# A change to a kernel

A Trainium2 kernel in raw Bass. Each change is traced through the code before it is run; then its result is given, and at the end why.

## The inputs

From the reference program:

~~~python
kernel_name = 'mk_conv_seq_d2_conv_nhwc512_r4_d6e3ec'
~~~

The reference program's inputs, by name, type and shape:

~~~text
x: float32 [8, 32, 32, 128]
L0_conv_ln_scale: float32 [128]
L0_conv_ln_bias: float32 [128]
L0_conv_w_qkv: float32 [128, 384]
L0_conv_b_qkv: float32 [384]
L0_conv_w_out: float32 [128, 128]
L0_conv_b_out: float32 [128]
L1_conv_Win: float32 [128, 128]
L1_conv_b_in: float32 [128]
L1_conv_Wq: float32 [128, 128]
L1_conv_Wk: float32 [128, 128]
L1_conv_Wv: float32 [128, 128]
L1_conv_g1: float32 [128]
L1_conv_be1: float32 [128]
L1_conv_g2: float32 [128]
L1_conv_be2: float32 [128]
L1_conv_Wf1: float32 [128, 256]
L1_conv_bf1: float32 [256]
L1_conv_Wf2: float32 [256, 128]
L1_conv_bf2: float32 [128]
L1_conv_Wout: float32 [128, 128]
L1_conv_bout: float32 [128]
~~~

## The kernel

This version passes the check below. Parts that the changes do not touch are left out, as marked.

~~~python
import concourse.bass as bass
from concourse import mybir
from collections import namedtuple
from contextlib import ExitStack
P = 128
IMAGES, SIDE, C = 8, 32, 128
T = SIDE * SIDE
TILES = T // P
HALF = 512
HEADS, HD = 8, 16
PAIRS = HEADS // 2
PARTS = 3
ROWS1 = PARTS * 2 * HD
MROW = PARTS * HD
STEPS = PAIRS * TILES
POOL = 4
GRID = SIDE // POOL
POS = GRID * GRID
TOPK = 16
FF = 2 * C
# ... lines 21 to 25 left out
AT_XN, AT_XN_SECOND = (6, 10), (8, 10)
AT_Q, AT_K, AT_V, AT_TOKX = (17, 19), (21, 23), (25, 29), (32, 37)
AT_BOUND, AT_FLAG = 28, 30
After = namedtuple("After", "tok norm1 t q1 pk sc rt rb sel s2 exp2 e2 pt tok2 norm2 tt2 t2 ff gelu wout out")
USUAL = After(tok=3, norm1=8, t=12, q1=13, pk=15, sc=(18, 19, 20, 21), rt=22, rb=23, sel=26, s2=27, exp2=28, e2=28, pt=30,
              tok2=31, norm2=34, tt2=33, t2=37, ff=(39, 39), gelu=39, wout=40, out=(41, 43))
# ... lines 32 to 37 stand in the diff
    k, m = ENDING.wout - STEPS, ENDING.tok + 1
    return before[:k] + last[:m] + before[k:] + last[m:]
def plan(n):
    return ENDING if n >= IMAGES - 2 else USUAL
def one_by_one(n):
# ... lines 43 to 49 stand in the diff
FIRST_STEPS = 18
def a_turns():
    turns = {}
    for g in range(STEPS * (IMAGES + 1)):
        for n in range(1, IMAGES):
            for use, steps in (("xn", xn_steps(n)), ("q", AT_Q), ("k", AT_K), ("v", AT_V), ("tokx", AT_TOKX),
                               ("bound", (AT_BOUND,)), ("flag", (AT_FLAG,))):
                for i, s in enumerate(steps):
# ... lines 58 to 64 stand in the diff
            *((at.ff[f], K_FF + 2 * f, 2) for f in range(2)), (at.wout, K_OUT, 2))
def b_turns():
# ... lines 67 to 73 stand in the diff
                    used[k % 2] += 1
    return turns
def two_layers(nc, x, ln_scale, ln_bias, w_qkv, b_qkv, w_out, b_out, Win, b_in, Wq, Wk, Wv, g1, be1, g2, be2,
               Wf1, bf1, Wf2, bf2, Wout, bout, out):
    fp32, f32r, bf16, i32 = mybir.dt.float32, mybir.dt.float32r, mybir.dt.bfloat16, mybir.dt.int32
    ALU = mybir.AluOpType
    ACT = mybir.ActivationFunctionType
    AX = mybir.AxisListType
    nc.disable_value_cache = True
    a_turn_of, b_turn_of = a_turns(), b_turns()
    x_v = x.rearrange("n (t a) w c -> n (a w) t c", t=TILES)
    out_v = out.rearrange("n (t a) w c -> n (a w) t c", t=TILES)
    with ExitStack() as ctx:
        def sb(name, shape, dt=fp32):
            return ctx.enter_context(nc.sbuf_tensor(name, shape, dt))
        def sem(name):
            return ctx.enter_context(nc.semaphore(name))
        wqkv_s, wo_s, win_s = sb("wqkv_s", [P, 3 * C]), sb("wo_s", [P, C]), sb("win_s", [P, C])
        wq1_s, wkv1_s, wf1_s = sb("wq1_s", [P, C]), sb("wkv1_s", [P, 2 * C]), sb("wf1_s", [P, FF])
        wk3 = sb("wk3", [P, PAIRS, PARTS, 2 * HD])
        wf2_s, wout_s = sb("wf2_s", [P, 2, C]), sb("wout_s", [P, C])
        cols = sb("cols", [P, 12])
# ... lines 96 to 100 left out
        w2o = sb("w2o", [P, 2, C])
        tok_bias, out_bias = sb("tok_bias", [P, C]), sb("out_bias", [P, C])
        win_sum, all_ones = sb("win_sum", [P, C]), sb("all_ones", [P, P])
        ident = sb("ident", [P, P])
        head_mask = sb("head_mask", [P, HEADS])
        below = sb("below", [POS, POS])
        iota_i, iota_f = sb("iota_i", [POS, TOPK], i32), sb("iota_f", [POS, TOPK])
        ones_row = sb("ones_row", [1, POS])
# ... lines 109 to 114 stand in the diff
        qh, ql, kh, kl = (sb(n, [P, T], f32r) for n in ("qh", "ql", "kh", "kl"))
        v_new = sb("v_new", [P, TILES, C])
        Qs = sb("Qs", [P, PAIRS, T], f32r)
        Ks = sb("Ks", [P, PAIRS, T], f32r)
        Va = sb("Va", [P, TILES, HEADS, 32])
        Pr = sb("Pr", [P, 3, 2, T])
        mx, mneg = sb("mx", [P, HEADS * TILES]), sb("mneg", [HEADS * TILES, P], f32r)
        OT, On, rden = sb("OT", [P, 16, 32]), sb("On", [P, 2, HALF]), sb("rden", [P, 16])
        attnT = sb("attnT", [P, T])
        tok, tT, q1T = sb("tok", [P, TILES, C]), sb("tT", [P, T]), sb("q1T", [P, T])
        hT, that = sb("hT", [P, 2, T]), sb("that", [P, TILES, C])
        st1, ln1 = sb("st1", [P, TILES, 6]), sb("ln1", [P, 8, TILES])
        pooled, pkv = sb("pooled", [P, POS]), sb("pkv", [POS, 2 * C])
        q1h, q1l = sb("q1h", [P, T], f32r), sb("q1l", [P, T], f32r)
# ... lines 129 to 136 stand in the diff
        bd_k, bd_v = sb("bd_k", [P, HEADS, TOPK]), sb("bd_v", [P, HEADS, HD])
# ... lines 138 to 143 stand in the diff
        S = ctx.enter_context(nc.psum_tensor("S", [P, 2, T], fp32))
        O = ctx.enter_context(nc.psum_tensor("O", [P, HALF], fp32))
        A = ctx.enter_context(nc.psum_tensor("A", [P, HALF], fp32))
        BC = [ctx.enter_context(nc.psum_tensor(f"BC{i}", [P, HALF], fp32)) for i in range(2)]
        qkv_in, fold_in, weights_in = sem("qkv_in"), sem("fold_in"), sem("weights_in")
        first_filled = sem("first_filled")
        first_act, first_dve = sem("first_act"), sem("first_dve")
        first_steps = sem("first_steps")
        consts = sem("consts")
        vsetup = sem("vsetup")
        folded = sem("folded")
        fold_copied, fold_added = sem("fold_copied"), sem("fold_added")
        half_xn = sem("half_xn")
        first_hi = sem("first_hi")
        x_in = sem("x_in")
        a_filled, a_drained = sem("a_filled"), sem("a_drained")
        b_filled = [sem("b_filled"), sem("c_filled")]
        b_drained = [sem("b_drained"), sem("c_drained")]
        ln0_ready, xn_ready, that_ready = sem("ln0_ready"), sem("xn_ready"), sem("that_ready")
        before_done = sem("before_done")
        att_done = sem("att_done")
        after_done = sem("after_done")
        squares_first, squares_ready = sem("squares_first"), sem("squares_ready")
        tokx_moved = sem("tokx_moved")
        means_ready = sem("means_ready")
        va_ready = sem("va_ready")
        stack_in = [sem(f"stack_in{j}") for j in range(PAIRS)]
        mrow_in = sem("mrow_in")
        max_filled, max_drained, mneg_ready, max_turned = sem("max_filled"), sem("max_drained"), sem("mneg_ready"), sem("max_turned")
        tile_copied = sem("tile_copied")
        scores_ready, probs_ready, pv_done = sem("scores_ready"), sem("probs_ready"), sem("pv_done")
        o_turned, on_ready, attn_in = sem("o_turned"), sem("on_ready"), [sem("attn_in0"), sem("attn_in1")]
        e2_exp, e2_ready, gelu_ready = sem("e2_exp"), sem("e2_ready"), sem("gelu_ready")
# ... lines 177 to 182 stand in the diff
        QKV_DMAS, FOLD_DMAS, WEIGHT_DMAS = 6, 8, 10 + PARTS
        STACK1_DMAS = PAIRS * PARTS
        ATTN_DMAS = 4
        FIRST_FLAG, FIRST_DVE = 8, 10
        FIRST = [A, O, BC[0], BC[1], S[:, 0, 0:HALF], S[:, 0, HALF:T], S[:, 1, 0:HALF], S[:, 1, HALF:T]]
        def a_after(n, use, i):
# ... lines 189 to 194 stand in the diff
            return t[:, 4 * h:4 * h + 4, :]
        def flat4(t, h):
            return tiles4(t, h).rearrange("p a c -> p (a c)")
        def wait_for_flag(eng, n):
            if n == 0:
                eng.wait_ge(first_dve, FIRST_FLAG)
            else:
                eng.wait_ge(a_drained, a_after(n, "flag", 0))
        block = ctx.enter_context(nc.Block())
        @block.sync
        def _(sp):
            def load_x(n):
                if n > 0:
                    sp.wait_ge(xn_ready, n)
                sp.dma_start(X[:, :, :], x_v[n]).then_inc(x_in, 16)
            def stack(n, j):
                if n > 0:
                    sp.wait_ge(scores_ready, 2 * STEPS * (n - 1) + 2 * TILES * (j + 1))
                for a in range(2):
                    d = 64 * a + MROW
                    sp.dma_start(Qs[d:d + 1, j, :].bitcast(fp32), no_maximum).then_inc(stack_in[j], 16)
                if n > 0:
                    sp.wait_ge(a_drained, a_after(n, "q", 1))
# ... lines 218 to 233 left out
            def row_maximum(n):
                sp.wait_ge(mneg_ready, n + 1)
# ... lines 236 to 239 left out
            def stack1(n):
                for part, q in enumerate((q1h, q1h, q1l)):
                    if part == 0:
                        sp.wait_ge(q1h_ready, n + 1)
                    if part == 2:
                        sp.wait_ge(q1l_ready, n + 1)
                    for j in range(PAIRS):
                        r = 2 * HD * j
                        sp.dma_start(Q1s[2 * HD * part:2 * HD * (part + 1), j, :].bitcast(fp32), q[r:r + 2 * HD, :].bitcast(fp32))\
                            .then_inc(q1_stacked, 16)
            def attn_out(n, j):
                if j == 0 and n > 0:
                    for h in range(2):
                        sp.wait_ge(b_drained[h], b_after(n - 1, K_TOK + h))
                sp.wait_ge(on_ready, PAIRS * n + j + 1)
                for a in range(2):
                    for c in range(2):
                        r, d = 32 * (2 * a + c), HD * (2 * j + a)
# ... lines 258 to 264 stand in the diff
            for group, loads in (
                    (qkv_in, ((LNS, col(ln_scale, 0)), (LNB, col(ln_bias, 0)), (wqkv_s[:, :], w_qkv), (BQ, col(b_qkv, 0)),
                              (BK, col(b_qkv, C)), (rows[:, 0, :], b_qkv[2 * C:3 * C].partition_broadcast(P)))),
                    (fold_in, ((wo_s[:, :], w_out), (wf2_s[:, :, :], Wf2.rearrange("(a p) c -> p a c", a=2)),
                               (win_s[:, :], Win), (wout_s[:, :], Wout), (BO, col(b_out, 0)), (BF2, col(bf2, 0)),
                               (rows[:, 1, :], b_in.partition_broadcast(P)), (rows[:, 2, :], bout.partition_broadcast(P))))):
                for dst, src in loads:
                    sp.dma_start(dst, src).then_inc(group, 16)
            sp.wait_ge(vsetup, 1)
            def key_ones(j):
                for a in range(2):
                    r = 64 * a + MROW
                    sp.dma_start(Ks[r:r + 1, j, :].bitcast(fp32), k_ones[:, :]).then_inc(stack_in[j], 16)
# ... lines 278 to 288 left out
            def image(n):
# ... lines 290 to 293 left out
                wait_for_flag(sp, n)
                sp.sem_inc(sp_passed, 1)
                with sp.If(sp.value_load(flag[0:1, 0:1], min_val=0, max_val=HEADS) > 0):
                    row_maximum(n)
                with sp.Else():
                    sp.sem_inc(mrow_in, 16 * HEADS)
# ... lines 300 to 302 left out
                if n > 0:
                    stack1(n - 1)
# ... lines 305 to 307 left out
                if n + 1 < IMAGES:
                    stack(n + 1, 0)
                attn_out(n, 2)
                if n + 1 < IMAGES:
                    stack(n + 1, 1)
            for n in range(IMAGES):
# ... lines 314 to 320 stand in the diff
        def _(pool):
            def wait(signal, value):
                pool.wait_ge(signal, value)
                pool.sem_inc(pool_passed, 1)
            def step(n, ins):
                ins.then_inc(consts, 1)
                pool.wait_ge(consts, n)
            step(1, pool.memset(ident[:, :], 0.0))
            step(2, pool.affine_select(out=ident[:, :], in_=ident[:, :], compare_op=ALU.not_equal, fill=1.0, base=0,
                                       pattern=[[-1, P]], channel_multiplier=1))
            step(3, pool.memset(head_mask[:, :], 1.0))
            step(4, pool.affine_select(out=head_mask[:, :], in_=head_mask[:, :], compare_op=ALU.is_ge, fill=0.0, base=0,
                                       pattern=[[-HD, HEADS]], channel_multiplier=1))
            step(5, pool.affine_select(out=head_mask[:, :], in_=head_mask[:, :], compare_op=ALU.is_ge, fill=0.0,
                                       base=HD - 1, pattern=[[HD, HEADS]], channel_multiplier=-1))
# ... lines 336 to 345 stand in the diff
                    wait(first_filled, 2)
                else:
                    wait(a_filled, a_after(n - 1, "xn", 1))
                ln = ln0[n % 2]
                for t in range(TILES):
                    ins = pool.tensor_scalar(xn[:, t, :], X[:, t, :], ln[:, 0, t:t + 1], ln[:, 1, t:t + 1],
                                             ALU.subtract, ALU.mult)
                ins.then_inc(xn_ready, 1)
            def place_v(n, j):
                if n == 0:
                    wait(first_dve, 6)
                else:
                    wait(a_drained, a_after(n, "v", 1))
# ... lines 359 to 362 left out
            def means_share(n):
# ... lines 364 to 367 left out
                for t in range(TILES):
                    ins = pool.tensor_scalar(tokx_new[:, t, :], win_sum[:, :], ln0[n % 2][:, 0, t:t + 1], None, ALU.mult)
                ins.then_inc(means_ready, 1)
            def square(n):
                wait(a_drained, a_after(n, "k", 1))
                for i, part in enumerate((qh, kh)):
                    ins = pool.tensor_tensor(squares[:, i, :], part[:, :].bitcast(fp32), part[:, :].bitcast(fp32), ALU.mult)
                ins.then_inc(squares_ready, 1)
            def q1_rest(n):
                wait(q1h_ready, n + 1)
                if n > 0:
                    wait(q1_stacked, 16 * STACK1_DMAS * n)
                pool.tensor_tensor(q1l[:, :], q1T[:, :], q1h[:, :].bitcast(fp32), ALU.subtract).then_inc(q1l_ready, 1)
# ... lines 381 to 383 left out
            def image(n):
                if n > 0:
                    place_v(n, 3)
                    wait(b_drained[1], b_after(n - 1, K_TOK + 1))
                    wait(a_drained, a_after(n, "tokx", 1))
# ... lines 389 to 396 left out
                if n > 0:
                    q1_rest(n - 1)
                if n == 0:
                    square(1)
                if n + 2 < IMAGES:
                    normalise(n + 2)
                if 0 < n < IMAGES - 1:
                    square(n + 1)
                if n + 1 < IMAGES:
                    for j in range(3):
# ... lines 407 to 413 stand in the diff
                if b_turn_of[n, k] > 0:
                    pe.wait_ge(b_drained[k % 2], b_turn_of[n, k])
                return BC[k % 2], b_filled[k % 2]
            def b_ready(n, k):
                pe.wait_ge(b_drained[k % 2], b_after(n, k))
            def a_turn(n, use, i):
                if a_turn_of[n, use, i] > 0:
                    pe.wait_ge(a_drained, a_turn_of[n, use, i])
            def sums_of_squares(bank, filled):
                for i in range(2):
                    for h in range(2):
                        r = 32 * (2 * i + h)
                        mm = pe.matmul(bank[r:r + 32, :], head_mask_b[:, :], squares[:, i, h * HALF:(h + 1) * HALF],
                                       start=True, stop=True)
                mm.then_inc(filled, 1)
            def before_tasks(n, s):
                if s in xn_steps(n):
# ... lines 431 to 433 left out
                    for t in range(4):
                        mm = pe.transpose(A[:, t * P:(t + 1) * P], xn[:, 4 * h + t, :], ident[:, :])
                    mm.then_inc(a_filled, 1)
# ... lines 437 to 473 left out
            def scores(n, s, c):
# ... lines 475 to 480 left out
                for a in range(2):
                    head = slice(64 * a, 64 * a + MROW + 1)
                    mm = pe.matmul(S[:, c, a * HALF:(a + 1) * HALF], Ks[head, j, kb * P:(kb + 1) * P],
                                   Qs[head, j, c * HALF:(c + 1) * HALF], start=True, stop=True)
                mm.then_inc(scores_ready, 1)
            def weighted(n, s):
# ... lines 487 to 492 left out
                for a in range(2):
                    for c in range(2):
                        r = 32 * (2 * a + c)
                        mm = pe.matmul(O[r:r + 32, :], Va[:, kb, 2 * j + a, :], Pr[:, (STEPS * n + s) % 3, c, a * HALF:(a + 1) * HALF],
                                       start=(kb == 0), stop=(kb == TILES - 1))
                mm.then_inc(pv_done, 1)
            def turn4(bank, filled, src, h):
                for t in range(4):
                    mm = pe.transpose(bank[:, t * P:(t + 1) * P], src[:, 4 * h + t, :], ident[:, :])
                mm.then_inc(filled, 1)
            def by_token(bank, filled, pairs, h):
                for t in range(4):
                    c = (4 * h + t) * P
                    for i, (lhs, w) in enumerate(pairs):
                        mm = pe.matmul(bank[:, t * P:(t + 1) * P], lhs[:, c:c + P], w, start=(i == 0),
                                       stop=(i == len(pairs) - 1))
                mm.then_inc(filled, 1)
            def after_tasks(n, s):
                at = plan(n)
                if s == at.tok:
                    for side in range(2):
                        pe.wait_ge(attn_in[side], 16 * ATTN_DMAS * (PAIRS // 2) * (n + 1))
                    for h in range(2):
                        by_token(*b_turn(n, K_TOK + h), [(attnT, wow[:, :])], h)
                if s == at.t:
                    for h in range(2):
                        pe.wait_ge(that_ready, 4 * n + 1 + h)
                        turn4(*b_turn(n, K_T + h), that, h)
                if s == at.q1:
                    for h in range(2):
                        b_ready(n, K_T + h)
                        bank, filled = b_turn(n, K_Q1 + h)
                        pe.matmul(bank[:, :], wq1_s[:, :], half(tT, h), start=True, stop=True).then_inc(filled, 1)
# ... lines 526 to 538 stand in the diff
                        b_ready(n, K_PK)
                        pe.wait_ge(q1_stacked, 16 * STACK1_DMAS * (n + 1))
                    for h in range(2):
                        bank, filled = b_turn(n, K_SC + 2 * j + h)
# ... lines 543 to 549 stand in the diff
                if s == at.rb:
                    b_ready(n, K_RT)
                    bank, filled = b_turn(n, K_RB)
                    pe.matmul(bank[0:POS, 0:POS], ones_row[:, :], red[:, :], start=True, stop=True).then_inc(filled, 1)
                if s == at.sel:
                    pe.wait_ge(hot_ready, n + 1)
                    bank, filled = b_turn(n, K_SELK)
                    pe.matmul(bank[:, 0:TOPK], pkv[:, 0:C], hot[:, 0, :], start=True, stop=True).then_inc(filled, 1)
                    bank, filled = b_turn(n, K_SELV)
                    pe.matmul(bank[:, 0:C], hot[:, :, :].rearrange("p a b -> p (a b)"), pkv[:, C:2 * C],
                              start=True, stop=True).then_inc(filled, 1)
# ... lines 561 to 566 left out
                if s == at.pt:
                    for h in range(2):
                        pe.wait_ge(e2_ready, 2 * n + 1 + h)
                        turn4(*b_turn(n, K_PT + h), E2[:, :, :].rearrange("p (t h) k -> p t (h k)", t=TILES), h)
                if s == at.tok2:
                    for h in range(2):
                        b_ready(n, K_PT + h)
                        by_token(*b_turn(n, K_TOK2 + h), [(E2T, bd_v[:, :, :].rearrange("p a b -> p (a b)"))], h)
                if s == at.tt2:
# ... lines 576 to 586 stand in the diff
                        b_ready(n, K_T2 + h)
# ... lines 588 to 594 stand in the diff
                            c = (4 * h + t) * P
# ... lines 596 to 608 stand in the diff
            pe.wait_ge(consts, 2)
            for _ in range(WAKE):
                pe.matmul(FIRST[4][:, 0:P], ident[:, :], ident[:, :], start=True, stop=True)
            for h in range(2):
                pe.wait_ge(xn_ready if h else half_xn, 1)
                turn4(FIRST[6 + h], first_filled, xn, h)
# ... lines 615 to 623 left out
            pe.transpose(BC[0][:, 2 * P:3 * P], wf2_s[:, 1, :], ident[:, :]).then_inc(folded, 1)
# ... lines 625 to 629 left out
            pe.matmul(BC[1][:, 2 * C:3 * C], wT[:, 2, :], wout_s[:, :], start=True, stop=True).then_inc(folded, 1)
# ... lines 631 to 683 left out
        def _(act):
            def drain_b(n, k):
                act.wait_ge(b_filled[k % 2], b_after(n, k))
                return BC[k % 2], b_drained[k % 2]
# ... lines 688 to 693 left out
            def before_tasks(n, s):
                if s in xn_steps(n):
# ... lines 696 to 698 left out
                    act.activation(half(xnT, h), A[:, :], ACT.Identity, bias=LNB, scale=LNS).then_inc(a_drained, 1)
            def after_tasks(n, s):
                at = plan(n)
                if s in (at.t, at.t2):
                    g, be, k0 = (G1, BE1, K_T) if s == at.t else (G2, BE2, K_T2)
                    for h in range(2):
                        bank, drained = drain_b(n, k0 + h)
                        act.activation(half(tT, h), bank[:, :], ACT.Identity, bias=be, scale=g).then_inc(drained, 1)
                if s == at.q1:
                    if n > 0:
                        act.wait_ge(q1_stacked, 16 * STACK1_DMAS * n)
                    for h in range(2):
                        bank, drained = drain_b(n, K_Q1 + h)
                        act.activation(half(q1T, h), bank[:, :], ACT.Copy).then_inc(drained, 1)
                if s in (at.pt, at.tt2):
                    dst, k0 = {at.pt: (E2T, K_PT), at.tt2: (tok2T, K_TT2)}[s]
                    if s == at.tt2 and n > 0:
                        act.wait_ge(out_done, 2 * 16 * n)
                    for h in range(2):
                        bank, drained = drain_b(n, k0 + h)
                        act.activation(half(dst, h), bank[:, :], ACT.Copy).then_inc(drained, 1)
                if s == at.exp2:
                    for h in range(2):
# ... lines 722 to 728 stand in the diff
                        act.activation(hT[:, f, :], hT[:, f, :], ACT.Gelu).then_inc(gelu_ready, 1)
            act.wait_ge(fold_in, 16 * FOLD_DMAS)
            act.wait_ge(consts, 2)
            act.activation(vecB[:, 0, :], ident[:, :], ACT.Identity, bias=BO, scale=0.0)
            act.activation(vecB[:, 1, :], ident[:, :], ACT.Identity, bias=BF2, scale=0.0).then_inc(fold_copied, 1)
            act.wait_ge(qkv_in, 16 * QKV_DMAS)
            for h in range(2):
                act.wait_ge(first_filled, 1 + h)
                act.activation(half(xnT, h), FIRST[6 + h][:, :], ACT.Identity, bias=LNB, scale=LNS)
                act.activation(half(xhT, h), FIRST[6 + h][:, :], ACT.Copy).then_inc(first_act, 1)
# ... lines 739 to 743 left out
            act.activation(wT[:, :, :].rearrange("p a c -> p (a c)"), BC[0][:, 0:3 * P], ACT.Copy).then_inc(fold_copied, 1)
            for i, part in enumerate((qh, kh)):
                if i == 1:
                    act.wait_ge(folded, 2)
                    act.activation(wow[:, :], BC[1][:, 0:C], ACT.Copy)
                    act.activation(w2o[:, :, :].rearrange("p a c -> p (a c)"), BC[1][:, C:3 * C], ACT.Copy).then_inc(fold_copied, 1)
# ... lines 750 to 769 left out
        def _(dve):
            def step(own, ins):
                ins.then_inc(own[0], 1)
                own[2] += 1
                dve.wait_ge(own[0], own[1] + own[2])
            def drain_a(n, use, i):
                dve.wait_ge(a_filled, a_after(n, use, i))
            def drain_b(n, k):
                dve.wait_ge(b_filled[k % 2], b_after(n, k))
                return BC[k % 2], b_drained[k % 2]
# ... lines 780 to 884 left out
            def normal_form(own, src, n, k):
# ... lines 886 to 889 left out
                for t in range(TILES):
                    ins = dve.tensor_scalar(that[:, t, :], src[:, t, :], ln1[:, 0, t:t + 1], ln1[:, 1, t:t + 1],
# ... lines 892 to 894 left out
            def after_tasks(n, s):
                at = plan(n)
                own = own_after
                if s == at.tok:
                    dve.wait_ge(tokx_moved, n + 1)
                    for h in range(2):
                        bank, drained = drain_b(n, K_TOK + h)
                        dve.tensor_tensor(flat4(tok, h), bank[:, :], flat4(tokx, h), ALU.add).then_inc(drained, 1)
                        dve.wait_ge(drained, b_after(n, K_TOK + h))
# ... lines 904 to 906 left out
                if s == at.norm1:
                    normal_form(own, tok, n - 1, K_T2)
                if s == at.t:
                    for h in range(2):
                        dve.wait_ge(b_drained[h], b_after(n, K_T + h))
                        fields = pooled[:, POS // 2 * h:POS // 2 * (h + 1)]
                        step(own, dve.tensor_reduce(fields.rearrange("p (y x) -> p y x", x=GRID),
                                                    half(tT, h).rearrange("p (y a x b) -> p y x a b", y=GRID // 2, a=POOL, x=GRID),
                                                    AX.XY, ALU.add))
                        dve.tensor_scalar(fields, fields, 1.0 / POOL ** 2, None, ALU.mult).then_inc(pooled_ready, 1)
# ... lines 917 to 926 stand in the diff
                        for a in range(2):
                            ins = dve.tensor_scalar(K1s[rows1, :, a, :], part[rows1, :, :].bitcast(fp32),
                                                    pair_mask[rows1, a:a + 1], None, ALU.mult)
                        return ins
                    low = slice(2 * HD, 4 * HD)
                    step(own, dve.tensor_copy(k1h[:, :, :], keys))
                    dve.tensor_tensor(k1l[low, :, :], keys[low, :, :], k1h[low, :, :].bitcast(fp32), ALU.subtract)
                    step(own, place(slice(0, ROWS1), k1h))
# ... lines 935 to 941 stand in the diff
                        k = K_SC + 2 * j + h
                        bank, drained = drain_b(n, k)
                        ins = dve.tensor_reduce(r8[:, 2 * j + h:2 * j + h + 1], bank[:, :], AX.X, ALU.max)
                        if k < K_RT - 1:
                            ins.then_inc(drained, 1)
                    if j == PAIRS - 1:
                        step(own, ins)
                        dve.tensor_reduce(r1[:, :], r8[:, :], AX.X, ALU.max).then_inc(b_drained[1], 1)
                if s == at.rt:
                    bank, drained = drain_b(n, K_RT)
                    step(own, dve.tensor_copy(rrow[:, :], bank[0:1, 0:P]))
                    dve.tensor_tensor(red[:, :], rrow[:, 0:POS], rrow[:, POS:2 * POS], ALU.max).then_inc(drained, 1)
                if s == at.rb:
                    bank, drained = drain_b(n, K_RB)
                    dve.tensor_copy(rB[:, :], bank[0:POS, 0:POS]).then_inc(drained, 1)
                    dve.wait_ge(drained, b_after(n, K_RB))
# ... lines 958 to 966 left out
                if s == at.sel:
                    mask = head_mask[:, :].unsqueeze(2)
                    bank, drained = drain_b(n, K_SELK)
                    dve.tensor_tensor(bd_k[:, :, :], bank[:, 0:TOPK].unsqueeze(1).to_broadcast([P, HEADS, TOPK]),
                                      mask.to_broadcast([P, HEADS, TOPK]), ALU.mult).then_inc(drained, 1)
                    bank, drained = drain_b(n, K_SELV)
# ... lines 973 to 975 left out
                if s == at.s2:
                    for h in range(2):
                        bank, drained = drain_b(n, K_S2 + h)
                        sc = bank[:, :].rearrange("p (g k) -> p g k", k=TOPK)
                        step(own, dve.tensor_reduce(m2[:, G * h:G * h + G], sc, AX.X, ALU.max))
                        dve.tensor_tensor(E2[:, G * h:G * h + G, :], sc,
                                          m2[:, G * h:G * h + G].unsqueeze(2).to_broadcast([P, G, TOPK]),
                                          ALU.subtract).then_inc(drained, 1)
                if s == at.e2:
                    for h in range(2):
# ... lines 986 to 989 left out
                        dve.tensor_tensor(E2[:, g, :], E2[:, g, :], m2[:, g].unsqueeze(2).to_broadcast([P, G, TOPK]),
                                          ALU.mult).then_inc(e2_ready, 1)
                if s == at.tok2:
                    for h in range(2):
                        bank, drained = drain_b(n, K_TOK2 + h)
                        dve.tensor_tensor(flat4(tok2, h), bank[:, :], flat4(tok, h), ALU.add).then_inc(drained, 1)
                        dve.wait_ge(drained, b_after(n, K_TOK2 + h))
                    step(own, statistics(tok2, st1))
                if s == at.norm2 - 2:
                    layer_norm(own, st1, ln1, LN1_EPS, after_done)
# ... lines 1000 to 1006 stand in the diff
                        bank, drained = drain_b(n, K_FF + 2 * f + h)
                        dve.tensor_scalar(hT[:, f, h * HALF:(h + 1) * HALF], bank[:, :], cols[:, 8 + f:9 + f], None, ALU.add)\
# ... lines 1009 to 1015 stand in the diff
            dve.memset(ones_row[:, :], 1.0)
            dve.memset(head_mask_b[:, :], 0.0)
# ... lines 1018 to 1024 stand in the diff
            own_before, own_after, own_attention = [before_done, 0, 0], [after_done, 0, 0], [att_done, 0, 0]
            own = [first_steps, 0, 0]
            dve.wait_ge(x_in, 16)
            step(own, statistics(X, st0))
            layer_norm(own, st0, ln0[0], LN0_EPS, ln0_ready, deviation=True)
            dve.wait_ge(ln0_ready, 1)
            for t in range(TILES):
                ins = dve.tensor_scalar(xn[:, t, :], X[:, t, :], ln0[0][:, 0, t:t + 1], ln0[0][:, 1, t:t + 1], ALU.subtract, ALU.mult)
                if t == 3:
                    ins.then_inc(half_xn, 1)
            ins.then_inc(xn_ready, 1)
            dve.wait_ge(qkv_in, 16 * QKV_DMAS)
            for i in range(4):
                hi, lo, bias = (kh, kl, BK) if i >= 2 else (qh, ql, BQ)
                dve.wait_ge(first_filled, 3 + i)
                dve.wait_ge(first_hi, 1 + i)
                dve.scalar_tensor_tensor(out=half(lo, i % 2), in0=FIRST[4 + i], scalar=bias, in1=half(hi, i % 2).bitcast(fp32),
                                         op0=ALU.add, op1=ALU.subtract).then_inc(first_dve, 1)
# ... lines 1043 to 1113 left out
~~~

## The check

Each version is built for the chip and then run in the instruction-level simulator with its race detector on. The run must end, and the outputs must be finite and agree with the reference within bounds. A version can fail by a data race, a semaphore race, a deadlock, NaN or inf, wrong values, a read of memory that it has not written, or a refusal by the build. The simulator fills memory that was never written with NaN and refuses most reads of bytes that still belong to an earlier tile.

## Change 1, to the kernel above

~~~diff
--- before.py
+++ after.py
@@ -32,6 +32,7 @@
 ENDING = After(tok=3, norm1=8, t=12, q1=13, pk=14, sc=(17, 18, 19, 20), rt=21, rb=22, sel=23, s2=24, exp2=25, e2=25, pt=27,
                tok2=28, norm2=30, tt2=29, t2=32, ff=(33, 33), gelu=33, wout=34, out=(35, 36))
 AFTER_END = 44
+LAST = IMAGES - 1
 def tail():
     last = [(IMAGES - 1, s) for s in range(AFTER_END)]
     before = [(IMAGES - 2, s) for s in range(STEPS, AFTER_END)]
@@ -43,7 +44,7 @@
     return n in (0, IMAGES - 1)
 def xn_steps(n):
     return AT_XN_SECOND if n == 1 else AT_XN
-WARM = {ENDING.tok: 4, ENDING.t: 28, ENDING.pk: 8, ENDING.sc[0]: 36, ENDING.sel: 8, ENDING.pt: 16, ENDING.t2: 22, ENDING.out[0]: 8}
+WARM = {ENDING.tok: 4, ENDING.t: 8, ENDING.pk: 2, ENDING.sc[0]: 8, ENDING.sel: 4, ENDING.pt: 12, ENDING.t2: 10}
 WAKE = 24
 K_TOK, K_T, K_Q1, K_PK, K_PV, K_SC, K_RT, K_RB, K_SELK, K_SELV = 0, 2, 4, 6, 7, 8, 16, 17, 18, 19
 K_S2, K_PT, K_TOK2, K_TT2, K_T2, K_FF, K_OUT = 20, 22, 24, 26, 28, 30, 34
@@ -58,7 +59,12 @@
                     if s == g - STEPS * (n - 1):
                         turns[n, use, i] = len(turns)
     return turns
-def b_uses(at):
+def b_uses(n):
+    at = plan(n)
+    if n == LAST:
+        return ((at.tok, K_TOK, 2), (at.t, K_T, 2), (at.q1, K_Q1, 2), (at.pk, K_PK, 2), (at.sc[0], K_SC, 2), (at.rt, K_RT, 1),
+                (at.rb, K_RB, 1), (at.sel, K_SELK, 2), (at.s2, K_S2, 2), (at.pt, K_PT, 2), (at.tok2, K_TOK2, 2),
+                (at.tt2, K_TT2, 2), (at.t2, K_T2, 2))
     return ((at.tok, K_TOK, 2), (at.t, K_T, 2), (at.q1, K_Q1, 2), (at.pk, K_PK, 2),
             *((at.sc[j], K_SC + 2 * j, 2) for j in range(PAIRS)), (at.rt, K_RT, 1), (at.rb, K_RB, 1), (at.sel, K_SELK, 2),
             (at.s2, K_S2, 2), (at.pt, K_PT, 2), (at.tok2, K_TOK2, 2), (at.tt2, K_TT2, 2), (at.t2, K_T2, 2),
@@ -67,7 +73,7 @@
     turns, used = {}, [0, 0]
     steps = [(n, g - STEPS * (n + 1)) for g in range(STEPS, STEPS * IMAGES) for n in range(IMAGES - 1)]
     for n, step in steps + tail():
-        for s, k0, count in b_uses(plan(n)):
+        for s, k0, count in b_uses(n):
             if s == step:
                 for k in range(k0, k0 + count):
                     turns[n, k] = used[k % 2]
@@ -109,6 +115,7 @@
         X, xn = sb("X", [P, TILES, C]), sb("xn", [P, TILES, C])
         xhT, xnT = sb("xhT", [P, T]), sb("xnT", [P, T])
         squares, head_mask_b = sb("squares", [P, 2, T], bf16), sb("head_mask_b", [P, 32], bf16)
+        warmed = sb("warmed", [1, 1])
         peak, prow, flag = sb("peak", [P, 1]), sb("prow", [1, 256]), sb("flag", [1, 1], i32)
         st0, ln0 = sb("st0", [P, TILES, 6]), [sb(f"ln0_{i}", [P, 8, TILES]) for i in range(2)]
         tokx_new, tokx = sb("tokx_new", [P, TILES, C]), sb("tokx", [P, TILES, C])
@@ -129,8 +136,8 @@
         Q1s = sb("Q1s", [ROWS1 + 1, PAIRS, T], f32r)
         no_maximum = Q1s[ROWS1:ROWS1 + 1, 0, :].bitcast(fp32)
         k1h, k1l = sb("k1h", [ROWS1, PAIRS, POS], f32r), sb("k1l", [ROWS1, PAIRS, POS], f32r)
-        K1s = sb("K1s", [ROWS1, PAIRS, 2, POS], f32r)
-        pair_mask = sb("pair_mask", [ROWS1, 2])
+        K1s = sb("K1s", [P, PAIRS, 2, POS], f32r)
+        pair_mask = sb("pair_mask", [P, 2])
         r8, r1, rrow, red = sb("r8", [P, 8]), sb("r1", [P, 1]), sb("rrow", [1, P]), sb("red", [1, POS])
         rB, rsel, rcol = sb("rB", [POS, POS]), sb("rsel", [POS, POS]), sb("rcol", [POS, 1])
         rgt, rank, hot = sb("rgt", [POS, POS]), sb("rank", [POS, 1]), sb("hot", [POS, HEADS, TOPK])
@@ -138,6 +145,7 @@
         m2, den2 = sb("m2", [P, TILES * HEADS]), sb("den2", [P, TILES * HEADS])
         E2, Y = sb("E2", [P, TILES * HEADS, TOPK]), sb("Y", [P, TILES, C])
         E2T = hT[:, 1, :]
+        k1_last = [K1s[:, i, :, :].rearrange("p a k -> p (a k)") for i in range(2)]
         Qt = q1h[:, 0:HALF].rearrange("p (j q) -> p j q", j=PAIRS)
         tok2T, tok2 = Y[:, :, :].rearrange("p t c -> p (t c)"), E2[:, :, :].rearrange("p (t g) k -> p t (g k)", t=TILES)
         k_ones = Y[0:1, :, :].rearrange("o t c -> o (t c)")
@@ -177,6 +185,7 @@
         q1h_ready, q1l_ready, q1_stacked = sem("q1h_ready"), sem("q1l_ready"), sem("q1_stacked")
         pooled_ready, hot_ready = sem("pooled_ready"), sem("hot_ready")
         out_done = sem("out_done")
+        last_filled, last_ff, last_out = sem("last_filled"), sem("last_ff"), sem("last_out")
         sp_passed, pool_passed, pe_passed, dve_passed = sem("sp_passed"), sem("pool_passed"), sem("pe_passed"), sem("dve_passed")
         STACK_DMAS = 2 * (2 * PARTS + 1)
         MAX_TILES = HEADS * TILES
@@ -189,6 +198,8 @@
             return a_turn_of[n, use, i] + 1
         def b_after(n, k):
             return b_turn_of[n, k] + 1
+        LAST_BANKS = [S[:, 0, 0:HALF], S[:, 0, HALF:T], S[:, 1, 0:HALF], S[:, 1, HALF:T]], [BC[0][:, :], BC[1][:, :], A[:, :], O[:, :]]
+        OUT_BANKS = [A, O]
         def half(t, h):
             return t[:, h * HALF:(h + 1) * HALF]
         def tiles4(t, h):
@@ -258,7 +269,10 @@
                         sp.dma_start(attnT[d:d + HD, c * HALF:(c + 1) * HALF], On[r:r + HD, j % 2, :]).then_inc(attn_in[j % 2], 16)
             def store(n):
                 for h in range(2):
-                    sp.wait_ge(b_drained[h], b_after(n, K_OUT + h))
+                    if n == LAST:
+                        sp.wait_ge(last_out, h + 1)
+                    else:
+                        sp.wait_ge(b_drained[h], b_after(n, K_OUT + h))
                     sp.dma_start(out_v[n][:, 4 * h:4 * h + 4, :], tiles4(Y, h)).then_inc(out_done, 16)
             col = lambda v, s: v[s:s + C].rearrange("(p o) -> p o", o=1)
             load_x(0)
@@ -314,7 +328,6 @@
                 image(n)
             attn_out(IMAGES - 1, 3)
             store(IMAGES - 2)
-            stack1(IMAGES - 1)
             store(IMAGES - 1)
             sp.wait_ge(out_done, 2 * 16 * IMAGES)
         @block.gpsimd
@@ -336,10 +349,10 @@
             step(6, pool.memset(below[:, :], 1.0))
             step(7, pool.affine_select(out=below[:, :], in_=below[:, :], compare_op=ALU.is_gt, fill=0.0, base=0,
                                        pattern=[[-1, POS]], channel_multiplier=1))
-            for i in range(PARTS):
+            for i in range(PAIRS):
                 step(8 + i, pool.tensor_copy(pair_mask[2 * HD * i:2 * HD * (i + 1), :], head_mask[0:2 * HD, 0:2]))
-            step(11, pool.iota(iota_i[:, :], pattern=[[1, TOPK]], base=0, channel_multiplier=0))
-            step(12, pool.memset(Va[:, :, :, :], 1.0))
+            step(12, pool.iota(iota_i[:, :], pattern=[[1, TOPK]], base=0, channel_multiplier=0))
+            step(13, pool.memset(Va[:, :, :, :], 1.0))
             def normalise(n):
                 wait(ln0_ready, n + 1)
                 if n == 1:
@@ -407,7 +420,6 @@
                         place_v(n + 1, j)
             for n in range(IMAGES):
                 image(n)
-            q1_rest(IMAGES - 1)
         @block.tensor
         def _(pe):
             def b_turn(n, k):
@@ -526,13 +538,17 @@
                 if s == at.pk:
                     pe.wait_ge(pooled_ready, 2 * n + 2)
                     bank, filled = b_turn(n, K_PK)
-                    for j in range(PAIRS):
+                    if n == LAST:
+                        mm = pe.matmul(bank[:, 0:POS], wkv1_s[:, 0:C], pooled[:, :], start=True, stop=True)
+                    for j in range(PAIRS if n < LAST else 0):
                         mm = pe.matmul(bank[0:ROWS1, j * POS:(j + 1) * POS], wk3[:, j, :, :].rearrange("p a b -> p (a b)"),
                                        pooled[:, :], start=True, stop=True)
                     mm.then_inc(filled, 1)
                     bank, filled = b_turn(n, K_PV)
                     pe.matmul(bank[0:POS, 0:2 * C], pooled[:, :], wkv1_s[:, :], start=True, stop=True).then_inc(filled, 1)
-                for j in range(PAIRS):
+                if n == LAST and s == at.sc[0]:
+                    last_scores()
+                for j in range(PAIRS if n < LAST else 0):
                     if s != at.sc[j]:
                         continue
                     if j == 0:
@@ -543,7 +559,7 @@
                         pe.matmul(bank[:, :], K1s[:, j, :, :].rearrange("p a b -> p (a b)"), half(Q1s[0:ROWS1, j, :], h),
                                   start=True, stop=True).then_inc(filled, 1)
                 if s == at.rt:
-                    b_ready(n, K_RT - 1)
+                    b_ready(n, K_SC + 1 if n == LAST else K_RT - 1)
                     bank, filled = b_turn(n, K_RT)
                     pe.sem_inc(pe_passed, 1)
                     pe.transpose(bank[0:1, 0:P], r1[:, :], ident[:, :]).then_inc(filled, 1)
@@ -576,11 +592,24 @@
                     for h in range(2):
                         b_ready(n, K_TOK2 + h)
                         turn4(*b_turn(n, K_TT2 + h), tok2, h)
+                    if n == LAST:
+                        for h in range(2):
+                            b_ready(n, K_TT2 + h)
+                            for t in range(4):
+                                c = (4 * h + t) * P
+                                pe.matmul(OUT_BANKS[h][:, t * P:(t + 1) * P], tok2T[:, c:c + P], wout_s[:, :],
+                                          start=(t == 0), stop=False)
                 if s == at.t2:
                     for h in range(2):
                         pe.wait_ge(that_ready, 4 * n + 3 + h)
                         turn4(*b_turn(n, K_T2 + h), that, h)
-                for f in range(2):
+                if n == LAST and s == at.t2:
+                    for h in range(2):
+                        b_ready(n, K_T2 + h)
+                        for f in range(2):
+                            pe.matmul(LAST_BANKS[0][2 * f + h], wf1_s[:, f * C:(f + 1) * C], half(tT, h), start=True, stop=True)\
+                                .then_inc(last_ff, 1)
+                for f in range(2 if n < LAST else 0):
                     if s != at.ff[f]:
                         continue
                     for h in range(2):
@@ -588,7 +617,7 @@
                         bank, filled = b_turn(n, K_FF + 2 * f + h)
                         pe.matmul(bank[:, :], wf1_s[:, f * C:(f + 1) * C], half(tT, h), start=True, stop=True)\
                             .then_inc(filled, 1)
-                if s == at.wout:
+                if s == at.wout and n < LAST:
                     for h in range(2):
                         bank, filled = b_turn(n, K_OUT + h)
                         for t in range(4):
@@ -596,13 +625,31 @@
                             pe.matmul(bank[:, t * P:(t + 1) * P], tok2T[:, c:c + P], wout_s[:, :], start=(t == 0), stop=False)
                 if s in at.out:
                     h = at.out.index(s)
+                    bank, filled = (OUT_BANKS[h], last_filled) if n == LAST else (BC[h], b_filled[h])
                     for f in range(2):
-                        pe.wait_ge(gelu_ready, 2 * n + 1 + f)
+                        pe.wait_ge(gelu_ready, 2 * n + 1 + f + (2 * h if n == LAST else 0))
                         for t in range(4):
                             c = (4 * h + t) * P
-                            mm = pe.matmul(BC[h][:, t * P:(t + 1) * P], hT[:, f, c:c + P], w2o[:, f, :],
+                            mm = pe.matmul(bank[:, t * P:(t + 1) * P], hT[:, f, c:c + P], w2o[:, f, :],
                                            start=False, stop=(t == 3 and f == 1))
-                    mm.then_inc(b_filled[h], 1)
+                    mm.then_inc(filled, 1)
+            def last_scores():
+                b_ready(LAST, K_PK)
+                pe.wait_ge(q1l_ready, LAST + 1)
+                pe.wait_ge(a_drained, len(a_turn_of))
+                pe.wait_ge(o_turned, PAIRS * IMAGES)
+                for i in range(2):
+                    b_turn(LAST, K_SC + i)
+                for h in range(2):
+                    for part, (k1, q1) in enumerate(((0, q1h), (1, q1h), (0, q1l))):
+                        for j in range(PAIRS):
+                            pair = slice(2 * HD * j, 2 * HD * (j + 1))
+                            mm = pe.matmul(LAST_BANKS[h][j], k1_last[k1][pair, :], half(q1[pair, :], h),
+                                           start=(part == 0), stop=(part == PARTS - 1))
+                            if h == 1 and part == PARTS - 1:
+                                mm.then_inc(b_filled[j] if j < 2 else last_filled, 1)
+                    if h == 0:
+                        mm.then_inc(last_filled, 1)
             def by_token_first(bank, lhs, w, h):
                 by_token(bank, first_filled, [(lhs, w)], h)
             pe.sem_inc(max_filled, 1)
@@ -722,7 +769,15 @@
                         act.wait_ge(b_drained[h], b_after(n, K_S2 + h))
                         g = slice(TILES * HEADS // 2 * h, TILES * HEADS // 2 * (h + 1))
                         act.activation(E2[:, g, :], E2[:, g, :], ACT.Exp, scale=SCALE).then_inc(e2_exp, 1)
-                if s == at.gelu:
+                if n == LAST and s == at.tt2:
+                    act.activation(warmed[:, :], ident[0:1, 0:1], ACT.Gelu)
+                if n == LAST and s == at.gelu:
+                    for h in range(2):
+                        for f in range(2):
+                            act.wait_ge(last_ff, 2 * h + f + 1)
+                            act.activation(hT[:, f, h * HALF:(h + 1) * HALF], LAST_BANKS[0][2 * f + h], ACT.Gelu,
+                                           bias=cols[:, 8 + f:9 + f]).then_inc(gelu_ready, 1)
+                if n < LAST and s == at.gelu:
                     for f in range(2):
                         for h in range(2):
                             act.wait_ge(b_drained[h], b_after(n, K_FF + 2 * f + h))
@@ -917,10 +972,28 @@
                 if s == at.q1:
                     if n > 0:
                         dve.wait_ge(q1_stacked, 16 * STACK1_DMAS * n)
-                    for h in range(2):
-                        dve.wait_ge(b_drained[h], b_after(n, K_Q1 + h))
-                    dve.tensor_copy(q1h[:, :], q1T[:, :]).then_inc(q1h_ready, 1)
-                if s == at.pk:
+                    if n == LAST:
+                        for h in range(2):
+                            dve.wait_ge(b_drained[h], b_after(n, K_Q1 + h))
+                            step(own, dve.tensor_copy(half(q1h, h), half(q1T, h)))
+                            ins = dve.tensor_tensor(half(q1l, h), half(q1T, h), half(q1h, h).bitcast(fp32), ALU.subtract)
+                        ins.then_inc(q1l_ready, 1)
+                    else:
+                        for h in range(2):
+                            dve.wait_ge(b_drained[h], b_after(n, K_Q1 + h))
+                        dve.tensor_copy(q1h[:, :], q1T[:, :]).then_inc(q1h_ready, 1)
+                if s == at.pk and n == LAST:
+                    bank, drained = drain_b(n, K_PK)
+                    for a in range(2):
+                        ins = dve.tensor_scalar(K1s[:, 0, a, :], bank[:, 0:POS], pair_mask[:, a:a + 1], None, ALU.mult)
+                    step(own, ins)
+                    for a in range(2):
+                        ins = dve.scalar_tensor_tensor(out=K1s[:, 1, a, :], in0=bank[:, 0:POS], scalar=pair_mask[:, a:a + 1],
+                                                       in1=K1s[:, 0, a, :].bitcast(fp32), op0=ALU.mult, op1=ALU.subtract)
+                    ins.then_inc(drained, 1)
+                    bank, drained = drain_b(n, K_PV)
+                    dve.tensor_copy(pkv[:, :], bank[0:POS, 0:2 * C]).then_inc(drained, 1)
+                elif s == at.pk:
                     bank, drained = drain_b(n, K_PK)
                     keys = bank[0:ROWS1, 0:PAIRS * POS].rearrange("p (j k) -> p j k", j=PAIRS)
                     def place(rows1, part):
@@ -935,7 +1008,20 @@
                     place(low, k1l).then_inc(drained, 1)
                     bank, drained = drain_b(n, K_PV)
                     dve.tensor_copy(pkv[:, :], bank[0:POS, 0:2 * C]).then_inc(drained, 1)
-                for j in range(PAIRS):
+                if n == LAST and s == at.sc[0]:
+                    dve.wait_ge(last_filled, 1)
+                    dve.tensor_reduce(r8[:, 0:1], S[:, :, :].rearrange("p c q -> p (c q)"), AX.X, ALU.max)
+                    for i in range(2):
+                        bank, drained = drain_b(n, K_SC + i)
+                        ins = dve.tensor_reduce(r8[:, 1 + i:2 + i], bank[:, :], AX.X, ALU.max)
+                        if i == 0:
+                            ins.then_inc(drained, 1)
+                    for i in range(2):
+                        dve.wait_ge(last_filled, 2 + i)
+                        ins = dve.tensor_reduce(r8[:, 3 + i:4 + i], OUT_BANKS[i][:, :], AX.X, ALU.max)
+                    step(own, ins)
+                    dve.tensor_reduce(r1[:, :], r8[:, 0:5], AX.X, ALU.max).then_inc(b_drained[1], 1)
+                for j in range(PAIRS if n < LAST else 0):
                     if s != at.sc[j]:
                         continue
                     for h in range(2):
@@ -1000,7 +1086,7 @@
                     own[2] += 1
                 if s == at.norm2:
                     normal_form(own, tok2, n, K_T)
-                for f in range(2):
+                for f in range(2 if n < LAST else 0):
                     if s != at.ff[f]:
                         continue
                     for h in range(2):
@@ -1009,7 +1095,11 @@
                             .then_inc(drained, 1)
                 if s in at.out:
                     h = at.out.index(s)
-                    bank, drained = drain_b(n, K_OUT + h)
+                    if n == LAST:
+                        dve.wait_ge(last_filled, 4 + h)
+                        bank, drained = OUT_BANKS[h], last_out
+                    else:
+                        bank, drained = drain_b(n, K_OUT + h)
                     dve.tensor_tensor(tiles4(Y, h), bank[:, :].rearrange("p (t c) -> p t c", t=4),
                                       out_bias[:, :].unsqueeze(1).to_broadcast([P, 4, C]), ALU.add).then_inc(drained, 1)
             dve.memset(all_ones[:, :], 1.0)
@@ -1018,7 +1108,7 @@
             dve.memset(no_maximum, 0.0)
             dve.memset(k_ones[:, :], 1.0).then_inc(vsetup, 1)
             dve.sem_inc(max_drained, 2)
-            dve.wait_ge(consts, 11)
+            dve.wait_ge(consts, 12)
             dve.wait_ge(vsetup, 1)
             dve.tensor_copy(head_mask_b[:, 0:HEADS], head_mask[:, :])
             dve.tensor_copy(iota_f[:, :], iota_i[:, :]).then_inc(vsetup, 1)
~~~

### Trace

1. Hunks in order.
 - `LAST` = 7. `WARM` is shortened and loses its `out[0]` key.
 - `b_uses(n)`: image 7 keeps one K_SC pair (8, 9) and drops K_FF and K_OUT.
 - SBUF: `warmed` [1,1] is new. `K1s` and `pair_mask` grow from 96 to 128 partitions. `k1_last` views K1s.
 - Semaphores: `last_filled`, `last_ff`, `last_out` are new.
 - Banks: `LAST_BANKS` is the four banks of S, then BC0, BC1, A, O. `OUT_BANKS` is A, O.
 - SP: `store(7)` waits on `last_out`; `stack1(7)` is removed.
 - Pool: four pair_mask copies, iota is step 12, Va is step 13; `q1_rest(7)` is removed.
 - PE: image 7 has a new pk matmul, `last_scores`, and new rt wait, tt2, t2 and out code.
 - ACT: a Gelu into `warmed`, and Gelu straight from PSUM.
 - DVE: image 7 gets new q1, pk, sc and out code; the consts wait becomes 12.

2. Constants. `for i in range(PAIRS)` gives steps 8, 9, 10, 11, then 12 and 13, with no gap in the counts. `dve.wait_ge(consts, 12)` covers iota and all four copies, so DVE's `pair_mask` reads come later. The copies start at partitions 0, 32, 64, 96, and each takes `head_mask[0:32, 0:2]`, so row 32j+r is 1 for head a when r//16 = a. Could a reader of Va be released early? `place_v` is on Pool, after step 13's own wait. Other waits on consts in left-out lines cannot be seen.

3. B turns. For image 7 the PE order is tok, t, q1, pk(6,7), sc(8,9), rt 16, rb 17, sel 18,19, then s2 through t2. Each k takes one turn of bank k%2. Each is filled once and drained once in the same order. `store` no longer uses K_OUT for n = 7. `normal_form(own, tok, n - 1, K_T2)` at n = 7 uses image 6, which keeps its entry.
 The tail runs (6,32),(6,33), then image 7 steps 0..3, then (6,34..43), then image 7 from step 4. Image 6's output in BC0/BC1 is therefore finished before image 7's step 12, and `b_turns` follows the same list.

4. q1 for image 7. DVE waits for `q1_stacked` 16*12*7. That needs `stack1(6)`, which itself waited for `q1l_ready` 7. Can the DVE increment of `q1l_ready` stand in for one from Pool? Pool gives 7 (images 0..6), and SP's wait for 7 precedes the DVE write through `q1_stacked`, so DVE's is the eighth on every schedule. The same wait puts the old DMA reads of q1h and q1l and Pool's old read and write before the overwrite. `step(own, tensor_copy(half(q1h, h), ...))` completes before the subtraction reads q1h. The `q1h_ready` 8 and `q1_stacked` 8 waits went with `stack1(7)`, `q1_rest(7)` and the skipped `sc` branch. No printed wait for them remains.

5. pk for image 7. `bank[:, 0:POS]` = Wk^T times pooled gives [128, 64], channels on partitions. Are the first 128 columns of `wkv1_s` the key weights? `pkv[:, 0:C]` from the same tensor feeds K_SELK, so yes. DVE writes `K1s[:, 0, a, :]` as the masked f32r high part and waits by `step`. Then `scalar_tensor_tensor` writes bank*mask minus high into `K1s[:, 1, a, :]`. Only one tensor input is in PSUM, as the Trainium skill's PSUM page requires. PE's reads of K1s for image 6 precede the K_PK matmul on PE, and the skill's TensorE page has matmuls complete in program order; DVE waits for K_PK.

6. `last_scores`. Operands are `k1_last[k1][32j:32j+32]` [32,128] and `half(q1[pair], h)` [32,512], both at partition 0/32/64/96. The products are kh*qh, kl*qh, kh*ql. The earlier stack has k1l only at `low` (part 1) against (q1h, q1h, q1l), so the same three products arise. Row (a,k) of the output holds head 2j+a, as before.
 Do two row tiles meet in one bank? h=0 puts j=0..3 into four different S banks, h=1 into BC0, BC1, A, O. Each bank sees a single row tile for its three parts, with `start` on part 0 only. The row-tile collision on the PSUM page therefore does not arise within this block.

7. Are the eight banks free?
 - BC0, BC1: `b_ready(LAST, K_PK)` and the two `b_turn` calls cover K_PK and K_PV.
 - A: `len(a_turn_of)` = 7 images * (2+2+2+2+2+1+1) = 84. Pool already waits for `a_after(7, "tokx", 1)`, the last turn (83+1 = 84), so the value is reachable and means every A drain has happened.
 - O: `o_turned` 32 = 4*8, one per pair, is the last turn of O.
 - S: the weighted matmuls use Pr from exponentials of S. Their probability wait is in left-out lines (487 to 492), but the final O turn depends on those matmuls and hence on the S reads.

8. Counts. `last_filled` becomes 1 after h=0; j=0 and j=1 at h=1 fill `b_filled`; j=2 and j=3 give 2 and 3; the outputs give 4 and 5. DVE waits 1, K_SC, K_SC+1, 2, 3, later 4+h. These match. The reduction over `S[:, :, :]` reads 2048 elements in four banks; the Trainium skill's advanced-details page allows several PSUM banks in one read. PE meanwhile writes only BC, A, O. r8 columns 0..4 are all written, `step` waits, and only `r8[:, 0:5]` is read. r1's reduction gives `b_drained[1]`, and PE at rt waits for K_SC+1, so r1 is ready and all eight banks have been read.

9. tt2. PE waits for both tok2T halves from ACT and writes A and O with start at t=0. Columns t=1..3 find cleared bits and overwrite. Does anything touch A or O before step 35? rt, rb, sel, s2, pt, tok2, t2 use BC; FF uses S. The warm matmuls' target bank is in left-out lines; the only printed dummy target is `FIRST[4]`, a bank of S, in the wake loop. Had they gone to A or O at t2, the partial sums would suffer. No printed line says they do.

10. FF and Gelu. PE order is (h0,f0),(h0,f1),(h1,f0),(h1,f1), bank 2f+h, `last_ff` 1..4. ACT waits 2h+f+1 and reads the same bank, with bias `cols[:, 8+f]` as DVE used before. hT[:,1] is E2T; its tok2 reads precede FF on PE, so the overwrite is ordered. `gelu_ready` becomes 15, 16, 17, 18; PE waits 15+f+2h. Each output half reads only its own columns of hT. ACT drains K_T2 at step 32, before gelu at 33, so PE's `b_ready(K_T2+h)` cannot lock.

11. Output. DVE writes Y half h, which aliases tok2T half h. PE's tok2T reads at tt2 precede `last_filled` 4 in matmul order. `last_out` reaches 1, 2, and SP stores after each. ACT's tok2T write waits for `out_done` 224, image 6's two stores included; SP reaches `store(6)` without depending on image 7's tail beyond `attn_out(7, 3)`. `warmed` reads initialised `ident` and has no reader. K1s grows only in partitions, so per-partition space changes by just `warmed`.

12. Weighing. No printed line gives a race, an unmet wait or a wrong product. The riskiest new access is the reuse of A, O and S by `last_scores`. It is closed by `pe.wait_ge(a_drained, len(a_turn_of))`, `pe.wait_ge(o_turned, PAIRS * IMAGES)` and, for the later reuse, `b_ready(n, K_SC + 1 ...)`. The remaining doubt is the unseen bank of the warm matmuls. The forecast is a pass.

Verdict before the run: it passes the check (chance of passing: 80 in 100).

### Result

The version was refused by the build.

~~~text
AssertionError: matmul contraction dimension (K) mismatch: lhsT has 128, rhs has 96
  line 423, in two_layers: @block.tensor
  line 723, in _: image(n)
  line 715, in image: after_tasks(n - 1, s)
  line 559, in after_tasks: pe.matmul(bank[:, :], K1s[:, j, :, :].rearrange("p a b -> p (a b)"), half(Q1s[0:ROWS1, j, :], h),
~~~

## Trying a fix

The message refuses a matmul whose `lhsT` has 128 partitions and whose `rhs` has 96. The quoted call is the usual score product of images 0 to 6. Its `rhs` is `half(Q1s[0:ROWS1, j, :], h)`, and `ROWS1 = PARTS * 2 * HD` is 3 * 2 * 16 = 96. Its `lhsT` is `K1s[:, j, :, :]`, which takes every partition. The change set this off by declaring `K1s` with `P` = 128 instead of `ROWS1`, while this reader kept its full slice. Image 7 needs the larger tile for `k1_last`, so the declaration must stay; the older reader has to name its 96 rows. Rows 96 to 127 are not written for images 0 to 6. The other older uses, in `place`, already slice `K1s` and `pair_mask` by `rows1`.

~~~diff
--- before.py
+++ after.py
@@ -557,5 +557,5 @@
                     for h in range(2):
                         bank, filled = b_turn(n, K_SC + 2 * j + h)
-                        pe.matmul(bank[:, :], K1s[:, j, :, :].rearrange("p a b -> p (a b)"), half(Q1s[0:ROWS1, j, :], h),
+                        pe.matmul(bank[:, :], K1s[0:ROWS1, j, :, :].rearrange("p a b -> p (a b)"), half(Q1s[0:ROWS1, j, :], h),
                                   start=True, stop=True).then_inc(filled, 1)
                 if s == at.rt:
~~~

Both operands now span 96 partitions, the same rows as before the change, so the contraction matches and no unwritten row is read. The patch adds no count and no space. The build stopped before PE's new code for image 7, so a second fault may have been hidden: the target bank of the warm matmuls against A and O, or a wait in left-out lines. The printed counts agree, which makes a pass more likely than not. Chance of passing: 72 in 100.

The patched version passed the check.

The pass confirms that the row slice cures the fault for the check and that the refusal hid no second fault that the check finds; the patched version was not run on a chip. It adds no order and keeps the whole change, image 7's 128-row `K1s` included. The forecast's doubt about the warm matmuls, whose bank stands in left-out lines, did not turn into a failure. The run does not show which bank they write.

## Why change 1 failed

A matmul contracts over partitions, so its stationary and moving operands must span equally many; the build's assertion enforces this. Before the change a bare `:` on the first dimension of `K1s` was safe, because the declaration itself stopped at `ROWS1`. The old `place` calls fill exactly those rows, through `slice(0, ROWS1)` and `low`, so naming them in the matmul gives the images before `LAST` the operand they had.

On a chip. The build refuses this version, so no program exists and nothing reaches a chip.

The trace in hindsight. No step recounted the operand shapes of the old scores matmul after the resize. Step 1 listed "`K1s` and `pair_mask` grow from 96 to 128 partitions", and step 5 mentioned "PE's reads of K1s for image 6" for their order alone. The matmul stands in the diff as an unchanged context line, in the hunk after the one with the new loop header, so its shapes could be counted before any run. Step 11 returned to the resize only for space.

Step 12 rested its pass on "No printed line gives a race, an unmet wait or a wrong product", which leaves out operand shapes, and named the reuse of A, O and S as the riskiest access. Neither that reuse nor the bank of the warm matmuls, its remaining doubt, played a part in the refusal, and the patched version passed with both unchanged.

To carry over. When a change widens a buffer's partition dimension for a new path, find every remaining use that slices it with a bare `:` and recount its shape against the other operand; for a matmul, compare the partition counts of the stationary and moving operands.
